# A change to a kernel

A Trainium2 kernel in raw Bass for eight cores. Each change is traced through the code before it is run; then its result is given, and at the end why.

## The inputs

From the reference program:

~~~python
kernel_name = 'mk_seq_preln_d1_jaxref_2048_523892'
def setup_inputs(seed: int = 0):
    np.random.seed(seed)
    _w = jnp.asarray
    def _L0_attn_setup():
        import jax, jax.numpy as jnp
        import numpy as np
        DIM = 2048
        N_HEAD = 16
        HEAD_DIM = DIM // N_HEAD
        key = jax.random.key(seed)
        k1, k2, k3 = jax.random.split(key, 3)
        B, N = (8, 4096)
        x = jax.random.normal(k1, (B, N, DIM), dtype=jnp.float32)
        w_qkv = jax.random.normal(k2, (3 * DIM, DIM), dtype=jnp.float32) * DIM ** (-0.5)
        w_proj = jax.random.normal(k3, (DIM, DIM), dtype=jnp.float32) * DIM ** (-0.5)
        return {'x': x, 'w_qkv': w_qkv, 'w_proj': w_proj}
    _L0_attn_in = _L0_attn_setup()
    def _L0_ffn_setup():
        import jax, jax.numpy as jnp
        import numpy as np
        LHS_BITS = 8
        RHS_BITS = 8
        def fake_quant(x, bits, axes):
            qmax = 2.0 ** (bits - 1) - 1.0
            amax = jnp.max(jnp.abs(x), axis=axes, keepdims=True)
            scale = jnp.where(amax > 0, amax / qmax, jnp.ones_like(amax))
            q = jnp.clip(jnp.round(x / scale), -qmax, qmax) * scale
            return x + jax.lax.stop_gradient(q - x)
        key = jax.random.key(seed)
        k1, k2, k3 = jax.random.split(key, 3)
        B, S, D, F = (4, 2048, 2048, 2048)
        x = jax.random.normal(k1, (B, S, D), dtype=jnp.float32)
        kernel = jax.random.normal(k2, (D, F), dtype=jnp.float32) * (1.0 / np.sqrt(D))
        bias = jax.random.normal(k3, (F,), dtype=jnp.float32) * 0.02
        return {'x': x, 'kernel': kernel, 'bias': bias}
    _L0_ffn_in = _L0_ffn_setup()
    _d = {
        "L0_attn_x": _L0_attn_in["x"],
        "L0_attn_w_qkv": _L0_attn_in["w_qkv"],
        "L0_attn_w_proj": _L0_attn_in["w_proj"],
        "L0_ffn_kernel": _L0_ffn_in["kernel"],
        "L0_ffn_bias": _L0_ffn_in["bias"],
    }
    _x0 = _d["L0_attn_x"]
    _d["L0_attn_x"] = jax.random.normal(jax.random.fold_in(jax.random.key(seed), 1), (1, 8192, 2048), dtype=_x0.dtype)
    del _x0
    return _d
~~~

## The kernel

This version passes the check below. Parts that the changes do not touch are left out, as marked.

~~~python
import numpy as np
import ml_dtypes
import concourse.bass as bass
import concourse.mybir as mybir
from concourse.bass_utils import run_bass_kernel_spmd
BF = ml_dtypes.bfloat16
F32 = mybir.dt.float32
BF16 = mybir.dt.bfloat16
F16 = mybir.dt.float16
I16 = mybir.dt.int16
I8 = mybir.dt.int8
AF = mybir.ActivationFunctionType
ALU = mybir.AluOpType
AX = mybir.AxisListType
NL, D, H, HD, E = 1024, 2048, 16, 128, 6144
NT, NC, NE, NG = 8, 16, 48, 32
SCALE = float(HD) ** -0.5
EPS = 1e-5
GUARD = 1e-30
Q = 1.0 / 127.0
MAGIC = 12582912.0
NW, NX = 6, 4
HEADE, SE0, NP = 4, 6, 18
TAILE = NE - SE0 - 2 * NP
VT = 6
JOBS = ([(e, 0) for e in range(HEADE)] + [(e, 1) for e in range(HEADE)]
# ... lines 27 to 29 left out
NJ = len(JOBS)
JIDX = {jb: j for j, jb in enumerate(JOBS)}
NH = 2 * SE0
NQ = NJ - TAILE
P0 = TAILE
Y0 = P0 + 32
NS = Y0 + 32
YORD = ([(k, u) for u in range(4) for k in range(2)]
        + [(k, u) for k in range(2, NT) for u in range(4)])
YIDX = {ku: y for y, ku in enumerate(YORD)}
L0, LP = P0 + 5, 6
LASTF = ((0, 2), (2, 3), (3, 4))
LASTC = ((1536, 1792), (1792, 2048), (0, 512), (512, 1024), (1024, 1536))
SLOTB = (0, 1, 5)
def _qbank(j):
    if j >= NQ:
        return SLOTB[(j - NQ) % 3]
    if j >= NH:
        return (j - NH) % 3
    return {8: 5, 9: 1, 10: 3, 11: 2}.get(j, j % 5)
QBANK = [_qbank(j) for j in range(NJ)]
QPREV = [max([i for i in range(j) if QBANK[i] == QBANK[j]], default=None)
         for j in range(NJ)]
def wslot(e):
    if e < NW:
        return e
    if e < NW + NX:
        return e
    return (e - NW - NX) % NW
def wcount(e):
    return 16 * (1 + sum(wslot(i) == wslot(e) for i in range(e)))
PSTEPS = [(0, 0), (5, 1), (9, 2), (15, 3), (19, 4)]
PANEL = {(29 * i + a) // 4: (i, k) for i in range(NC // 2) for a, k in PSTEPS}
SETS = ((0, 1, 2), (4, 3, 5))
ORDER = (1, 5, 6, 2, 7, 3, 4)
def prod(p, m):
    return 7 * p + ORDER.index(m) + 1
def build_program():
    nc = bass.Bass("TRN2", target_bir_lowering=False,
                   dynamic_dma_scratch_size=8192)
    d_xatt = nc.dram_tensor("x_att", [NL, D], F32, kind="ExternalInput").ap()
    d_xres = nc.dram_tensor("x_res", [NL, D], F32, kind="ExternalInput").ap()
    d_wqkv = nc.dram_tensor("wqkv", [128 * NE, D], F32, kind="ExternalInput").ap()
    d_wp = nc.dram_tensor("wp", [512, 8192], F32, kind="ExternalInput").ap()
    d_wk = nc.dram_tensor("wk", [D, D], F32, kind="ExternalInput").ap()
    d_bias = nc.dram_tensor("bias", [1, D], F32, kind="ExternalInput").ap()
    d_ident = nc.dram_tensor("ident", [128, 128], F16, kind="ExternalInput").ap()
    d_idb = nc.dram_tensor("idb", [128, 128], BF16, kind="ExternalInput").ap()
    d_neg = nc.dram_tensor("neg", [128, 128], BF16, kind="ExternalInput").ap()
    d_out = nc.dram_tensor("out", [NL, D], F32, kind="ExternalOutput").ap()
    d_kq = nc.dram_tensor("kq_spill", [512, 8192], I8).ap()
    d_ks = nc.dram_tensor("ks_spill", [1, D], F32).ap()
    d_bq = nc.dram_tensor("bq_spill", [1, D], F32).ap()
    BASE = 8448
    def A(name, shape, dt, offset):
        return nc.alloc_sbuf_tensor_at(name, shape, dt, offset=BASE + offset)
# ... lines 86 to 106 left out
    idb = A("idb", [128, 128], BF16, offset=210944)
    neg = A("neg", [128, 128], BF16, offset=211200)
    cols = A("cols", [128, 312], F32, offset=211456)
    xbuf = [A(f"xbuf{t}", [128, 2048], F32,
              offset=(131072 + 8192 * t) if t < 6 else (65536 + 8192 * (t - 6)))
            for t in range(NT)]
    abuf = [A(f"abuf{i}", [128, 2048], F16, offset=81920 + 4096 * i)
            for i in range(4)]
    wkf = [A(f"wkf{i}", [128, 2048], F32, offset=163840 + 8192 * i)
           for i in range(2)]
    kqr = [A(f"kqr{i}", [128, 2048], I8, offset=212704 + 2048 * i)
           for i in range(2)]
    bw = A("bw", [32, 256], F32, offset=65536)
    kM = A("kM", [128, 256], F32, offset=204800)
    kMT = A("kMT", [128, 256], F32, offset=205824)
    kE = A("kE", [128, 512], F32, offset=204800)
    kRow = A("kRow", [128, 512], F32, offset=206848)
    kSm = A("kSm", [128, 64], F32, offset=211200)
    hst = A("hst", [128, 256], F32, offset=204800)
    sT = qT
    xqT = A("xqT", [128, 16384], BF16, offset=32768)
    yI = A("yI", [128, 16384], I16, offset=32768)
    xr = A("xr", [128, 16384], F32, offset=65536)
    kq = [A(f"kq{u}", [128, 8192], BF16,
            offset=16384 if u == 0 else 131072 + 16384 * (u - 1))
          for u in range(4)]
    V8 = [A(f"V8{i}", [128, 2048], BF16, offset=4096 * i) for i in range(2)]
# ... lines 134 to 139 left out
    def cc(i, n=1):
        return cols[:, i:i + n]
    C_BN = [0, 24]
    C_BN2 = [48, 72]
    C_MV = [96 + 2 * t for t in range(8)]
    C_RS = [112 + t for t in range(8)]
    C_NB = [120 + t for t in range(8)]
    C_KA, C_KS, C_KR = 128, 129, 130
    C_NM = [164, 168]
    C_DEN = [180, 184]
    C_RD = [188, 192]
    C_MV2 = [196 + 2 * t for t in range(8)]
    C_NMU = [212 + t for t in range(8)]
    C_RS2 = [220 + t for t in range(8)]
    C_AM = [228 + t for t in range(8)]
    C_SC = [287 + t for t in range(8)]
    C_RR = [244 + t for t in range(8)]
    C_SX = [252 + t for t in range(8)]
    C_YM = [260, 262]
    C_SY = [268 + t for t in range(8)]
    C_RY = [276 + t for t in range(8)]
    C_EPS = 284
    C_NHALF = 285
    pF = [nc.alloc_psum_tensor(f"pF{i}", [128, 512], F32) for i in range(6)]
    pH = [nc.alloc_psum_tensor(f"pH{i}", [128, 1024], F16) for i in range(2)]
# ... lines 165 to 168 left out
    def S_(name):
        if name not in sems:
            sems[name] = nc.semaphore(name).__enter__()
            cnt[name] = 0
        return sems[name]
    def inc(instr, name, k=1):
        h = S_(name)
        instr.then_inc(h, k)
        cnt[name] += k
        return (name, cnt[name])
    def wt(eng, handle):
        eng.wait_ge(S_(handle[0]), handle[1])
    def xr_half(b, h):
        c0 = 8192 * h + 1024 * b
        return xr[:, c0:c0 + 1024]
    def xr_quarter(b, u):
        c0 = 8192 * (u // 2) + 1024 * b + 512 * (u % 2)
        return xr[:, c0:c0 + 512]
    def xr_cols(b, c0, c1):
        o = 8192 * (c0 // 1024) + 1024 * b + c0 % 1024
        return xr[:, o:o + c1 - c0]
    def xr_tile(b):
        return xr.rearrange("p (h b c) -> p b h c", h=2, b=8)[:, b, :, :]
    def y_int(k):
        return yI[:, 2048 * k:2048 * (k + 1)]
    def halves(tile):
        return tile.rearrange("p (h c) -> p h c", h=2)
    def qkv_dst(e, h):
        T = (qT, kT, vT)[e // 16]
        return T.rearrange("p (x i t) -> p i x t", x=512, i=16, t=2)[
            :, e % 16, 256 * h:256 * h + 256, :]
    def qkv_src(j):
        return pF[QBANK[j]][:, :].rearrange("p (x t) -> p x t", x=256, t=2)
    def at_dst(t, hb):
        n0 = 128 * (t % 4)
        return aT.rearrange("p (h c n) -> p h c n", h=2, c=NC)[
            :, t // 4, 8 * hb:8 * hb + 8, n0:n0 + 128]
    def piece_dst(t, i):
        n0 = 128 * (t % 4) + 32 * i
        return aT.rearrange("p (h c n) -> p h c n", h=2, c=NC)[:, 1, :, n0:n0 + 32]
    def piece_cols(t):
        c0 = 96 + 32 * (t - VT)
        m2 = hst[:, c0:c0 + 8].rearrange("p (i k) -> p i k", i=4)
        return c0, m2, hst[:, c0 + 8:c0 + 12], hst[:, c0 + 12:c0 + 16]
    def pair_cols(p):
        return SE0 + 2 * p, SE0 + 2 * p + 1
    def pair_scale(p):
        return SCALE if SE0 + 2 * p < 16 else 1.0
    def bank_src(i):
        return pF[i][:, :].rearrange("p (x t) -> p x t", x=256, t=2)
    def part_src(p):
        return part[p % 2].rearrange("p (x t) -> p x t", x=256, t=2)
    def w_half(p, i, h):
        return wqb[wslot(pair_cols(p)[i])][:, 1024 * h:1024 * (h + 1)]
    def wait_pair_loaded(eng, p):
        for e in pair_cols(p):
            eng.wait_ge(S_(f"wL{wslot(e)}"), wcount(e))
    def wait_job_evac(eng, j):
        if j % 2 == 0:
            eng.wait_ge(S_("qEvV"), j // 2 + 1)
        else:
            eng.wait_ge(S_("qEvS"), j // 2 + 1)
    with nc.Block() as blk:
        @blk.sync
        def _(sync):
            for t in range(NT):
                inc(sync.dma_start(xbuf[t][:, :],
                                   d_xatt[128 * t:128 * (t + 1), :]),
                    f"xL{t}", 16)
                if t == 0:
                    inc(sync.dma_start(ident[:, :], d_ident[:, :]), "cL", 16)
            sync.wait_ge(S_("qMM"), 8)
            inc(sync.dma_start(idb[:, :], d_idb[:, :]), "cI", 16)
            inc(sync.dma_start(wkf[0][:, :], d_wk[0:128, :]), "kL0", 16)
            inc(sync.dma_start(wkf[1][:, :], d_wk[128:256, :]), "kL1", 16)
            inc(sync.dma_start(bw[:, 0:64],
                               d_bias.rearrange("o (p c) -> (o p) c", p=32)),
                "bL", 16)
            for ft in range(NC):
                if ft == 3:
                    sync.wait_ge(S_("bQ"), 1)
                    inc(sync.dma_start(
                        d_bq.rearrange("o (p c) -> (o p) c", p=32), bw[:, 0:64]),
                        "bSt", 16)
                sync.wait_ge(S_("kQ"), ft + 1)
                if ft == NC - 2:
                    inc(sync.dma_start(neg[:, :], d_neg[:, :]), "cN", 16)
                if ft + 2 < NC:
                    inc(sync.dma_start(
                        wkf[ft % 2][:, :],
                        d_wk[128 * (ft + 2):128 * (ft + 3), :]),
                        f"kL{ft % 2}", 16)
                u, f4 = ft // 4, ft % 4
                inc(sync.dma_start(
                    d_kq[128 * u:128 * (u + 1), 2048 * f4:2048 * (f4 + 1)],
                    kqr[ft % 2][:, :]), f"kSp{ft % 2}", 16)
                if ft % 2 == 1:
                    inc(sync.dma_start(d_ks[:, 128 * (ft - 1):128 * (ft + 1)],
                                       kRow[0:1, 0:256]), "kRs", 16)
            def out_store(k):
                sync.wait_ge(S_("yR"), k + 1)
                if k == NT - 2:
                    sync.wait_ge(S_("yRg"), 1)
                inc(sync.dma_start(
                    d_out[128 * k:128 * (k + 1), :].rearrange(
                        "p (h c) -> p h c", h=2), xr_tile(k)), "oS", 16)
            sync.wait_ge(S_("tO"), NG)
            sync.wait_ge(S_("bSt"), 16)
            inc(sync.dma_start(bqb[:, :], d_bq.partition_broadcast(128)),
                "bqL", 16)
            sync.wait_ge(S_("kRs"), 8 * NC)
            inc(sync.dma_start(ksb[:, :], d_ks.partition_broadcast(128)),
                "ksL", 16)
            for k in range(NT - 1):
                out_store(k)
            k = NT - 1
            for i, (c0, c1) in enumerate(LASTC):
                sync.wait_ge(S_("yRq"), i + 1)
                inc(sync.dma_start(
                    d_out[128 * k:128 * (k + 1), c0:c1],
                    xr_cols(k, c0, c1)), "oS", 16)
            sync.wait_ge(S_("oS"), 16 * (NT + 4))
        @blk.gpsimd
        def _(g):
            def wq_load(e):
                inc(g.dma_start(wqb[wslot(e)][:, :],
                                d_wqkv[128 * e:128 * (e + 1), :]),
                    f"wL{wslot(e)}", 16)
            def wp_load(u, i):
                inc(g.dma_start(wpq[u][:, 2048 * i:2048 * (i + 1)],
                                d_wp[128 * u:128 * (u + 1),
                                     2048 * i:2048 * (i + 1)]),
                    f"wpL{u}", 16)
            def rstd(t):
                g.wait_ge(S_("aVar"), t + 1)
                h = inc(g.tensor_tensor(cc(C_RS[t]), cc(C_MV[t] + 1), cc(C_NHALF),
                                        ALU.pow), "aRs")
                if t < 4:
                    wt(g, h)
                    g.wait_ge(S_("aMu"), t + 1)
                    inc(g.tensor_tensor(cc(C_NB[t]), cc(C_NB[t]), cc(C_RS[t]),
                                        ALU.mult), "aRs")
            def rstd4(t):
                g.wait_ge(S_("aVar"), t + 1)
                _, m2, rs, nb = piece_cols(t)
                h = inc(g.tensor_tensor(rs, m2[:, :, 1],
                                        cc(C_NHALF).broadcast_to([128, 4]),
                                        ALU.pow), "aRs4")
                wt(g, h)
                inc(g.tensor_tensor(nb, m2[:, :, 0], rs, ALU.mult), "aRs4")
            def kq_load(u):
                if u == 0:
                    g.wait_ge(S_("kSp0"), 128)
                    g.wait_ge(S_("kSp1"), 128)
                    g.wait_ge(S_("qMM"), NJ)
                else:
                    g.wait_ge(S_("pMM"), 28 + u)
                inc(g.dma_start(kq[u][:, :], d_kq[128 * u:128 * (u + 1), :],
                                max_dma_last_dim=2048), f"kqL{u}", 16)
            g.wait_ge(S_("vNh"), 1)
            rstd(0)
            for e in range(NW):
                if e < 5:
                    g.wait_ge(S_(f"xL{e + 1}"), 16)
                wq_load(e)
                if e < 5:
# ... lines 335 to 340 left out
            for e in range(2):
                g.wait_ge(S_("qMM"), JIDX[(e, 1)] + 1)
                wq_load(e + NW + NX)
            for e in range(2, NW):
                g.wait_ge(S_("qMM"), JIDX[(e, 1)] + 1)
                wq_load(e + NW + NX)
            for p in range(2, NP):
                e = NW + NX + NW + 2 * (p - 2)
                if e < NE:
                    g.wait_ge(S_("sMM"), prod(p, 4))
                    wq_load(e)
                    wq_load(e + 1)
            g.wait_ge(S_("sMM"), prod(NP - 1, 5))
            wp_load(0, 0)
            wp_load(0, 1)
            g.wait_ge(S_("sMM"), prod(NP - 1, 6))
            wp_load(0, 2)
            wp_load(0, 3)
            g.wait_ge(S_("sMM"), prod(NP - 1, 4))
            for i in range(4):
                wp_load(1, i)
            g.wait_ge(S_("kQ"), NC - 1)
            wp_load(2, 0)
            wp_load(2, 1)
            g.wait_ge(S_("kQ"), NC)
            wp_load(2, 2)
            wp_load(2, 3)
            def norm(n):
                g.wait_ge(S_("vRc"), n + 1)
                e3 = Ebuf[n % 2].rearrange("p (j n) -> p j n", j=4)
                rb = cc(C_RD[n % 2], 4).unsqueeze(2).broadcast_to([128, 4, 128])
                inc(g.tensor_tensor(e3, e3, rb, ALU.mult), "gNm")
            for n in range(NG):
                norm(n)
                if n < 4:
                    g.wait_ge(S_("qMM"), JIDX[(NE - TAILE + n, 1)] + 1)
                    wp_load(3, n)
                if n == 16:
                    kq_load(0)
# ... lines 380 to 396 left out
        def _(s):
            def norm(t):
                s.wait_ge(S_("aRs"), 2 * t + 2)
                inc(s.activation(abuf[t % 4][:, :], xbuf[t][:, :], AF.Identity,
                                 bias=cc(C_NB[t]), scale=cc(C_RS[t])), "aN")
            def norm4(t):
                s.wait_ge(S_("aRs4"), 2 * (t - VT) + 2)
                s.wait_ge(S_("aT"), 2 * (t - 3))
                _, _, rs, nb = piece_cols(t)
                for i in range(4):
                    cs = slice(512 * i, 512 * (i + 1))
                    inc(s.activation(abuf[t % 4][:, cs], xbuf[t][:, cs], AF.Identity,
                                     bias=nb[:, i:i + 1], scale=rs[:, i:i + 1]), "aN4")
            def at_evac(t):
                s.wait_ge(S_("aT"), 2 * t + 2)
                src = pH[1][:, :].rearrange("p (c n) -> p c n", c=8)
                inc(s.copy(at_dst(t, 1), src), "aEvS")
            def q_evac(j):
                e, h = JOBS[j]
                s.wait_ge(S_("qMM"), j + 1)
                if e < 16:
                    inc(s.activation(qkv_dst(e, h), qkv_src(j), AF.Copy,
                                     scale=SCALE), "qEvS" if j % 2 else "qEvV")
                else:
                    inc(s.copy(qkv_dst(e, h), qkv_src(j)), "qEvS")
            def u_seed(p):
                b1, b2, _ = SETS[p % 2]
                s.wait_ge(S_("sMM"), prod(p, 1))
                if p >= 2:
                    s.wait_ge(S_("sC12"), p - 1)
                else:
                    wait_job_evac(s, (9, 10)[p])
                inc(s.copy(pF[b2][:, :], pF[b1][:, :]), "sU1")
            def m5_part(p):
                s.wait_ge(S_("sMM"), prod(p, 5))
                inc(s.activation(part[p % 2][:, :], pB[p % 2], AF.Copy,
                                 scale=pair_scale(p)), "sP5")
            def u2_seed(p):
                _, b2, b3 = SETS[p % 2]
                s.wait_ge(S_("sMM"), prod(p, 6))
                if p < 2:
                    wait_job_evac(s, (11, 8)[p])
                inc(s.copy(pF[b3][:, :], pF[b2][:, :]), "sU2")
            def c11(p):
                e1, _ = pair_cols(p)
                if e1 == 16:
                    s.wait_ge(S_("bSt"), 16)
                s.wait_ge(S_("sMM"), prod(p, 2))
                inc(s.activation(qkv_dst(e1, 0), bank_src(SETS[p % 2][0]), AF.Copy,
                                 scale=pair_scale(p)), "sC11")
            def u3_part(p):
                s.wait_ge(S_("sMM"), prod(p, 7))
                if p >= 1:
                    s.wait_ge(S_("sC22"), p)
                inc(s.activation(part2[:, :], pF[SETS[p % 2][2]][:, :], AF.Copy,
                                 scale=pair_scale(p)), "sU3")
            def c21(p):
                _, e2 = pair_cols(p)
                s.wait_ge(S_("sMM"), prod(p, 4))
                inc(s.activation(qkv_dst(e2, 0), bank_src(SETS[p % 2][2]), AF.Copy,
                                 scale=pair_scale(p)), "sC21")
            def exps(g):
                s.wait_ge(S_("vMx"), g + 1)
                if g >= 2:
                    s.wait_ge(S_("vTr"), g - 1)
                for j in range(4):
                    cs = slice(128 * j, 128 * (j + 1))
                    i = s.activation(Ebuf[g % 2][:, cs], pF[3 + g % 2][:, cs],
                                     AF.Exp, bias=cc(C_NM[g % 2] + j),
                                     accum_out=cc(C_DEN[g % 2] + j))
                inc(i, "sEx")
            def mask(g):
                if g == 0:
                    s.wait_ge(S_("cN"), 16)
                    s.wait_ge(S_("sC12"), NP)
                if g >= 2:
                    s.wait_ge(S_("sEx"), g - 1)
                inc(s.copy(pF[3 + g % 2].rearrange("p (j n) -> p j n", j=4),
                           neg[:, :].unsqueeze(1).broadcast_to([128, 4, 128])), "sMk")
            def xres_load(b):
                s.wait_ge(S_("tS"), 4 * b + 4)
                s.wait_ge(S_("vP"), 2 * b + 2)
                inc(s.dma_start(
                    xr_tile(b), d_xres[128 * b:128 * (b + 1), :].rearrange(
                        "p (h c) -> p h c", h=2)), f"xrL{b}", 16)
            def st_evac(g):
                s.wait_ge(S_("tO"), g + 1)
                inc(s.copy(sT[:, 512 * g:512 * (g + 1)], pF[2][:, :]), "sSt")
            def lt_evac(n):
                s.wait_ge(S_("lT"), n + 1)
                inc(s.copy(xqT[:, 1024 * n:1024 * (n + 1)], pL), "lE")
            def l_center(b, h):
                cs = slice(1024 * h, 1024 * (h + 1))
                if h == 0:
                    s.wait_ge(S_("lMu"), b + 1)
                    if b >= 1:
                        s.wait_ge(S_("lQ"), 2 * b)
                inc(s.activation(zb[:, cs], xr_half(b, h), AF.Identity,
                                 bias=cc(C_NMU[b])), "lC")
            def l_rstd(b):
                h = inc(s.activation(cc(C_RS2[b]), cc(C_MV2[b] + 1), AF.Ln,
                                     bias=cc(C_EPS)), "sS")
                wt(s, h)
                inc(s.activation(cc(C_RS2[b]), cc(C_RS2[b]), AF.Exp,
                                 scale=-0.5), "lRs")
            def l_round(b, h):
                cs = slice(1024 * h, 1024 * (h + 1))
                if h == 0:
                    s.wait_ge(S_("lR"), b + 1)
                inc(s.activation(zb[:, cs], zb[:, cs], AF.Copy,
                                 bias=MAGIC, scale=cc(C_RR[b])), "lZ")
            def y_round(k):
                s.wait_ge(S_("yS"), k + 1)
                inc(s.activation(y_int(k), tt[k % 3][:, :], AF.Relu,
                                 scale=cc(C_RY[k])), "yZ")
# ... lines 512 to 574 left out
        def _(v):
# ... lines 576 to 590 left out
            def norm(t):
                v.wait_ge(S_("aRs"), t + 5)
                v.wait_ge(S_("aT"), 2 * (t - 3))
                inc(v.tensor_scalar(abuf[t % 4][:, :], xbuf[t][:, :], cc(C_MV[t]),
                                    cc(C_RS[t]), ALU.subtract, ALU.mult), "aN")
# ... lines 596 to 625 left out
            def x_transp(t):
                for i in range(4):
                    v.wait_ge(S_("aN4"), 4 * (t - VT) + i + 1)
                    inc(v.transpose(piece_dst(t, i),
                                    abuf[t % 4][:, 512 * i:512 * (i + 1)]), "aTd")
            def at_evac(t, both=False):
                v.wait_ge(S_("aT"), 2 * t + 1)
                src = pH[0][:, :].rearrange("p (c n) -> p c n", c=8)
                inc(v.tensor_copy(at_dst(t, 0), src), "aEvV")
                if both:
                    v.wait_ge(S_("aT"), 2 * t + 2)
                    src = pH[1][:, :].rearrange("p (c n) -> p c n", c=8)
                    inc(v.tensor_copy(at_dst(t, 1), src), "aEvS")
            def q_evac(j):
                e, h = JOBS[j]
                v.wait_ge(S_("qMM"), j + 1)
                if e < 16:
                    inc(v.tensor_scalar(qkv_dst(e, h), qkv_src(j), SCALE, None,
                                        ALU.mult), "qEvV")
                else:
                    inc(v.tensor_copy(qkv_dst(e, h), qkv_src(j)), "qEvV")
            def scale_of(amax, sc, rc, name):
                h = inc(v.tensor_scalar(sc, amax, Q, GUARD, ALU.mult, ALU.max),
                        "vS")
                wt(v, h)
                return inc(v.reciprocal(rc, sc), name)
            def bias_quant():
                hz = inc(v.memset(bw[:, 64:256], 0.0), "vS")
                v.wait_ge(S_("bL"), 16)
                wt(v, hz)
                h = inc(v.reduce_max(bw[:, 64:65], bw[:, 0:64], AX.X,
                                     apply_absolute_value=True), "vS")
                wt(v, h)
                h = inc(v.transpose(bw[:, 96:128], bw[:, 64:96]), "vS")
                wt(v, h)
                h = inc(v.reduce_max(bw[0:1, 192:193], bw[0:1, 96:128], AX.X), "vS")
                wt(v, h)
                h = scale_of(bw[0:1, 192:193], bw[0:1, 193:194], bw[0:1, 194:195],
                             "vS")
                wt(v, h)
                h0 = inc(v.tensor_copy(bw[0:1, 128:160],
                                       bw[0:1, 194:195].broadcast_to([1, 32])), "vS")
                h1 = inc(v.tensor_copy(bw[0:1, 160:192],
                                       bw[0:1, 193:194].broadcast_to([1, 32])), "vS")
                wt(v, h0)
                wt(v, h1)
                h = inc(v.transpose(bw[:, 64:128], bw[:, 128:192]), "vS")
                wt(v, h)
                h = inc(v.tensor_scalar(bw[:, 0:64], bw[:, 0:64], bw[:, 64:65], MAGIC,
                                        ALU.mult, ALU.add), "vS")
                wt(v, h)
                inc(v.tensor_scalar(bw[:, 0:64], bw[:, 0:64], MAGIC, bw[:, 96:97],
                                    ALU.subtract, ALU.mult), "bQ")
            def k_max(ft):
                v.wait_ge(S_(f"kL{ft % 2}"), 16 * (ft // 2 + 1))
                c0 = 128 * (ft % 2)
                w3 = wkf[ft % 2].rearrange("p (c n) -> p n c", c=NC)
                return inc(v.reduce_max(kM[:, c0:c0 + 128], w3, AX.X,
                                        apply_absolute_value=True), "vS")
            def k_scale(i, h0, h1):
                wt(v, h0)
                wt(v, h1)
                h = inc(v.transpose(kMT[:, :], kM[:, :]), "vS")
                wt(v, h)
                h = inc(v.tensor_reduce(
                    kSm[:, 0:8], kMT.rearrange("p (j n) -> p j n", j=8), AX.X,
                    ALU.max), "vS")
                wt(v, h)
                for q in range(1, 4):
                    h = inc(v.tensor_copy(kSm[0:32, 8 * q:8 * q + 8],
                                          kSm[32 * q:32 * q + 32, 0:8]), "vS")
                wt(v, h)
                h = inc(v.tensor_reduce(
                    kSm[0:32, 32:40],
                    kSm[0:32, 0:32].rearrange("p (q j) -> p j q", q=4), AX.X,
                    ALU.max), "vS")
                wt(v, h)
                h = inc(v.tensor_scalar(kSm[0:32, 40:48], kSm[0:32, 32:40], Q,
                                        GUARD, ALU.mult, ALU.max), "vS")
                wt(v, h)
                h = inc(v.reciprocal(kSm[0:32, 48:56], kSm[0:32, 40:48]), "vS")
                wt(v, h)
                for q in range(1, 4):
                    h = inc(v.tensor_copy(kSm[32 * q:32 * q + 32, 40:56],
                                          kSm[0:32, 40:56]), "vS")
                wt(v, h)
                h = inc(v.tensor_copy(
                    kE.rearrange("p (j n) -> p j n", j=16),
                    kSm[:, 40:56].unsqueeze(2).broadcast_to([128, 16, 32])),
                    "vS")
                wt(v, h)
                if i >= 1:
                    v.wait_ge(S_("kRs"), 16 * i)
                return inc(v.transpose(kRow[:, :], kE[:, :]), "vS")
            def k_quant(ft, h):
                wt(v, h)
                if ft >= 2:
                    v.wait_ge(S_(f"kSp{ft % 2}"), 16 * (ft // 2))
                c0 = 256 + 128 * (ft % 2)
                rb = kRow[:, c0:c0 + 128].unsqueeze(1).broadcast_to([128, NC, 128])
                inc(v.tensor_tensor(kqr[ft % 2].rearrange("p (c n) -> p c n", c=NC),
                                    wkf[ft % 2].rearrange("p (c n) -> p c n", c=NC),
                                    rb, ALU.mult), "kQ")
            kh = {}
            def panel(spot):
                if spot not in PANEL:
                    return
                i, k = PANEL[spot]
                if k < 2:
                    kh[k] = k_max(2 * i + k)
                elif k == 2:
                    kh[2] = k_scale(i, kh[0], kh[1])
                else:
                    k_quant(2 * i + k - 3, kh[2])
            def x_sum(m):
                a11, a21, a12, a22 = (aT[:, 4096 * i:4096 * (i + 1)]
                                      for i in range(4))
                if m == 2:
                    v.wait_ge(S_("vSx"), 1)
                elif m == 4:
                    v.wait_ge(S_("vSx"), 2)
                elif m == 3:
                    v.wait_ge(S_("qMM"), NH)
                    v.wait_ge(S_("vSx"), 3)
                out, i0, i1 = {
                    1: (tA[1][:, :], a12, a11),
                    2: (tA[2][:, :], a22, tA[1][:, :]),
                    4: (tA[4][:, :], a21, tA[2][:, :]),
                    3: (a12, a22, a12)}[m]
                inc(v.tensor_tensor(out, i0, i1, ALU.subtract), "vSx")
            def x_back():
                a12, a22 = (aT[:, 4096 * i:4096 * (i + 1)] for i in (2, 3))
                v.wait_ge(S_("sMM"), prod(NP - 1, 7))
                inc(v.tensor_tensor(a12, a22, a12, ALU.subtract), "vXb")
            def w_sum(p, m):
                a11, a12 = w_half(p, 0, 0), w_half(p, 0, 1)
                a21, a22 = w_half(p, 1, 0), w_half(p, 1, 1)
                if m == 0:
                    wait_pair_loaded(v, p)
                elif m == 1:
                    v.wait_ge(S_("wS"), 4 * p + 1)
                elif m == 3:
                    v.wait_ge(S_("wS"), 4 * p + 2)
                if p >= 1:
                    v.wait_ge(S_("sMM"), prod(p - 1, (5, 6, 7, 3)[m]))
                i0, i1, op = ((a21, a22, ALU.add),
                              (wS[0][:, :], a11, ALU.subtract),
                              (a11, a21, ALU.subtract),
                              (a12, wS[1][:, :], ALU.subtract))[m]
                inc(v.tensor_tensor(wS[m][:, :], i0, i1, op), "wS")
            def c22(p):
                e1, e2 = pair_cols(p)
                if e1 == 16:
                    v.wait_ge(S_("bSt"), 16)
                v.wait_ge(S_("sMM"), prod(p, 5))
                v.wait_ge(S_("sU3"), p + 1)
                inc(v.scalar_tensor_tensor(
                    qkv_dst(e2, 1), pB[p % 2].rearrange(
                        "p (x t) -> p x t", x=256, t=2), pair_scale(p),
                    part2.rearrange("p (x t) -> p x t", x=256, t=2),
                    ALU.mult, ALU.add), "sC22")
            def c12(p):
                e1, _ = pair_cols(p)
                v.wait_ge(S_("sMM"), prod(p, 3))
                v.wait_ge(S_("sP5"), p + 1)
                inc(v.scalar_tensor_tensor(
                    qkv_dst(e1, 1), bank_src(SETS[p % 2][1]), pair_scale(p),
                    part_src(p), ALU.mult, ALU.add), "sC12")
            def row_max(g):
                v.wait_ge(S_("tS"), g + 1)
                inc(v.tensor_reduce(
                    cc(C_NM[g % 2], 4),
                    pF[3 + g % 2].rearrange("p (j n) -> p j n", j=4), AX.X,
                    ALU.max, negate=True), "vMx")
            def a_recip(g):
                v.wait_ge(S_("sEx"), g + 1)
                if g >= 2:
                    v.wait_ge(S_("gNm"), g - 1)
                inc(v.reciprocal(cc(C_RD[g % 2], 4), cc(C_DEN[g % 2], 4)),
                    "vRc")
            def a_transp(g):
                v.wait_ge(S_("gNm"), g + 1)
                if g == 0:
                    v.wait_ge(S_("kRs"), 8 * NC)
                if g >= 2:
                    v.wait_ge(S_("tO"), g - 1)
                inc(v.transpose(aTT[g % 2][:, :], Ebuf[g % 2][:, :]), "vTr")
            def v8_evac(m):
                v.wait_ge(S_("vP"), m + 1)
                if m >= 4:
                    v.wait_ge(S_("tO"), 2 * m - 6)
                inc(v.tensor_copy(
                    V8[(m // 2) % 2][:, 1024 * (m % 2):1024 * (m % 2) + 1024],
                    pV), "vE")
            def p_evac(b, u):
                v.wait_ge(S_("pMM"), 4 * b + u + 1)
                if u == 0:
                    v.wait_ge(S_(f"xrL{b}"), 16)
                xq4 = xr_quarter(b, u)
                h = inc(v.tensor_tensor(xq4, pF[SLOTB[(P0 + 4 * b + u) % 3]][:, :], xq4,
                                        ALU.add), "pEv")
                wt(v, h)
                return inc(v.bn_stats(cc(C_BN2[b % 2] + 6 * u, 6), xq4), "vS")
            def l_mean(b, h):
                wt(v, h)
                h = inc(v.bn_aggr(cc(C_MV2[b], 2), cc(C_BN2[b % 2], 24)), "vS")
                wt(v, h)
                inc(v.tensor_scalar(cc(C_NMU[b]), cc(C_MV2[b]), -1.0, None,
                                    ALU.mult), "lMu")
            def l_max(b, h):
                cs = slice(1024 * h, 1024 * (h + 1))
                v.wait_ge(S_("lC"), 2 * b + h + 1)
                return inc(v.reduce_max(cc(C_AM[b] + 8 * h), zb[:, cs], AX.X,
                                        apply_absolute_value=True), "vS")
            def l_scale(b, h0, h1):
                wt(v, h0)
                wt(v, h1)
# ... lines 843 to 849 left out
            def l_quant(b, h):
                cs = slice(1024 * h, 1024 * (h + 1))
                v.wait_ge(S_("lZ"), 2 * b + h + 1)
                if b >= 1:
                    v.wait_ge(S_("lT"), 2 * b - 1 + h)
                inc(v.tensor_scalar(qx[:, cs], zb[:, cs], MAGIC, None,
                                    ALU.subtract), "lQ")
# ... lines 857 to 867 left out
            def y_bias(h, cs):
                wt(v, h)
                t7 = tt[(NT - 1) % 3][:, cs]
                return inc(v.tensor_tensor(t7, t7, bqb[:, cs], ALU.add), "vS")
            def y_scale(k):
                v.wait_ge(S_("yB"), YIDX[(k, 3)] + 1)
                h = inc(v.reduce_max(cc(C_YM[k % 2]), tt[k % 3][:, :], AX.X),
                        "vS")
                wt(v, h)
                scale_of(cc(C_YM[k % 2]), cc(C_SY[k]), cc(C_RY[k]), "yS")
            def y_add_half(k):
                v.wait_ge(S_("yZ"), k + 1)
                h0 = xr_half(k, 0)
                inc(v.scalar_tensor_tensor(h0, y_int(k)[:, 0:1024], cc(C_SY[k]), h0,
                                           ALU.mult, ALU.add), "yR")
            def y_add(k):
                v.wait_ge(S_("yZ"), k + 1)
                inc(v.scalar_tensor_tensor(xr_tile(k), halves(y_int(k)),
                                           cc(C_SY[k]), xr_tile(k), ALU.mult,
                                           ALU.add), "yR")
# ... lines 888 to 909 left out
            v.wait_ge(S_("qEvV"), 2)
            for j in range(4, NH, 2):
                q_evac(j)
                if j >= 6:
                    x_sum({6: 1, 8: 2, 10: 4}[j])
# ... lines 915 to 918 left out
            w_sum(0, 2)
            w_sum(0, 3)
            for p in range(NP):
                if p + 1 < NP:
                    w_sum(p + 1, 0)
                    w_sum(p + 1, 1)
                panel(3 * p)
                c22(p)
                if p + 1 < NP:
                    w_sum(p + 1, 2)
                panel(3 * p + 1)
                if p == 1:
                    bias_quant()
                elif p == NP - 1:
                    x_back()
                c12(p)
                if p + 1 < NP:
                    w_sum(p + 1, 3)
                panel(3 * p + 2)
            for j in range(NH, NQ):
                if j % 2 == 0:
                    q_evac(j)
                panel(3 * NP + j - NH)
            for sl in range(NS + 1):
                if sl < NG:
                    row_max(sl)
                if 1 <= sl <= NG:
                    a_transp(sl - 1)
                f = sl - 1
                if 0 <= f < TAILE and (NQ + f) % 2 == 0:
                    q_evac(NQ + f)
                if P0 <= f < Y0:
                    b, u = (f - P0) // 4, (f - P0) % 4
# ... lines 952 to 1027 left out
        def _(tn):
            def a_transpose(t):
                tn.wait_ge(S_("aN"), t + 1)
                for hb in range(2):
                    if t >= 1:
                        tn.wait_ge(S_("aEvV" if hb == 0 else "aEvS"), t)
                    for j in range(8):
                        c = 8 * hb + j
# ... lines 1036 to 1039 left out
            def q_part(j, c0, c1):
                e, h = JOBS[j]
                if c0 == 0:
# ... lines 1043 to 1046 left out
                    if j == NH:
                        tn.wait_ge(S_("sC11"), NP - 1)
                    elif j == NH + 1:
                        tn.wait_ge(S_("sC12"), NP - 1)
                    elif j == NH + 2:
                        tn.wait_ge(S_("sC21"), NP - 1)
                    elif j == NQ:
                        tn.wait_ge(S_("vXb"), 1)
                    elif j == NQ + 2:
                        tn.wait_ge(S_("sC21"), NP)
                for c in range(c0, c1):
                    mm = tn.matmul(pF[QBANK[j]][:, :],
# ... lines 1059 to 1132 left out
            def scores(g):
                if g == 0:
                    tn.wait_ge(S_("qEvV"), NQ // 2)
                    tn.wait_ge(S_("qEvS"), NQ // 2)
                    tn.wait_ge(S_("sC11"), NP)
                    tn.wait_ge(S_("sC21"), NP)
                if g == 16:
                    tn.wait_ge(S_("qEvV"), NJ // 2)
                    tn.wait_ge(S_("qEvS"), NJ // 2)
                    tn.wait_ge(S_("sC12"), NP)
                    tn.wait_ge(S_("sC22"), NP)
                tn.wait_ge(S_("sMk"), g + 1)
                for j in range(4):
# ... lines 1146 to 1150 left out
            def v_transpose(m):
                if m == 0:
                    tn.wait_ge(S_("cI"), 16)
                    tn.wait_ge(S_("sC22"), NP)
                else:
                    tn.wait_ge(S_("vE"), m)
# ... lines 1157 to 1161 left out
            def l_transpose(n):
                tn.wait_ge(S_("lQ"), n + 1)
                if n >= 1:
                    tn.wait_ge(S_("lE"), n)
                for j in range(8):
                    c0 = 1024 * (n % 2) + 128 * j
                    tr = tn.transpose(pL[:, 128 * j:128 * (j + 1)],
                                      qx[:, c0:c0 + 128], idb[:, :])
                inc(tr, "lT")
# ... lines 1171 to 1183 left out
            def p_part(b, u, c0, c1):
                f = P0 + 4 * b + u
                if c0 == 0:
# ... lines 1187 to 1190 left out
                    if f - 3 < P0:
                        wait_job_evac(tn, NQ + f - 3)
                    else:
                        tn.wait_ge(S_("pEv"), f - 3 - P0 + 1)
# ... lines 1195 to 1245 left out
            def warm(n):
                for i in range(n):
                    tn.matmul(pF[5][:, :], aTT[0][:, 0:128], aTT[0][:, :],
                              start=True, stop=True)
# ... lines 1250 to 1310 left out
_CACHE = {}
# ... lines 1312 to 1328 left out
    neg = m.astype(BF)
# ... lines 1330 to 1354 left out
def kernel(L0_attn_x, L0_attn_w_qkv, L0_attn_w_proj, L0_ffn_kernel, L0_ffn_bias):
    in_maps, rows_all = _host_inputs(L0_attn_x, L0_attn_w_qkv, L0_attn_w_proj,
                                     L0_ffn_kernel, L0_ffn_bias)
    if "p" not in _CACHE:
        _CACHE["p"] = build_program()
    res = run_bass_kernel_spmd(_CACHE["p"], in_maps, core_ids=list(range(8)))
    out = np.empty((1, 8192, 2048), dtype=np.float32)
    for k in range(8):
        out[0, rows_all[k]] = res.results[k]["out"]
    return out
~~~

## The check

Each version is built for the chip and then run in the instruction-level simulator with its race detector on. The run must end, and the outputs must be finite and agree with the reference within bounds. A version can fail by a data race, a semaphore race, a deadlock, NaN or inf, wrong values, a read of memory that it has not written, or a refusal by the build. The simulator fills memory that was never written with NaN and refuses most reads of bytes that still belong to an earlier tile. The race detector takes semaphore waits and drains, with what follows from them, as order. Queue order serves between TensorE's matmuls and transposes, except in the row-tile case below; on another engine it does not order a compute instruction's write after an earlier compute instruction's read, whatever the distance. It also counts as data races, when nothing orders them, two engines on one PSUM bank and 32-partition quadrant, reads included; two matmuls from different row tiles of one tiling mode into one bank and quadrant; and two Pool instructions in which different Q7 cores both read or both write the same 16 partitions, the cores being counted from each operand's start partition. A wait on an engine's compute instruction covers its earlier compute instructions. Most reads of SBUF or PSUM bytes last written under another tensor's name are refused, padding included.

## Change 1, to the kernel above

~~~diff
--- before.py
+++ after.py
@@ -58,8 +58,9 @@
     return (e - NW - NX) % NW
 def wcount(e):
     return 16 * (1 + sum(wslot(i) == wslot(e) for i in range(e)))
-PSTEPS = [(0, 0), (5, 1), (9, 2), (15, 3), (19, 4)]
-PANEL = {(29 * i + a) // 4: (i, k) for i in range(NC // 2) for a, k in PSTEPS}
+BP = 3
+KMAX = {i + (i >= BP): i for i in range(NC)}
+KQUANT = {p + 1: i for p, i in KMAX.items()}
 SETS = ((0, 1, 2), (4, 3, 5))
 ORDER = (1, 5, 6, 2, 7, 3, 4)
 def prod(p, m):
@@ -117,11 +118,13 @@
     kqr = [A(f"kqr{i}", [128, 2048], I8, offset=212704 + 2048 * i)
            for i in range(2)]
     bw = A("bw", [32, 256], F32, offset=65536)
-    kM = A("kM", [128, 256], F32, offset=204800)
-    kMT = A("kMT", [128, 256], F32, offset=205824)
-    kE = A("kE", [128, 512], F32, offset=204800)
-    kRow = A("kRow", [128, 512], F32, offset=206848)
-    kSm = A("kSm", [128, 64], F32, offset=211200)
+    kM = A("kM", [128, 128], F32, offset=204800)
+    kMT = A("kMT", [128, 128], F32, offset=205312)
+    kE = A("kE", [128, 128], F32, offset=205824)
+    kRow = [A(f"kRow{i}", [128, 128], F32, offset=206848 + 512 * i)
+            for i in range(2)]
+    kRec = A("kRec", [128, 128], F32, offset=207872)
+    kSm = A("kSm", [128, 32], F32, offset=208384)
     hst = A("hst", [128, 256], F32, offset=204800)
     sT = qT
     xqT = A("xqT", [128, 16384], BF16, offset=32768)
@@ -237,22 +240,22 @@
                     f"xL{t}", 16)
                 if t == 0:
                     inc(sync.dma_start(ident[:, :], d_ident[:, :]), "cL", 16)
+            sync.wait_ge(S_("aN"), 6)
+            inc(sync.dma_start(wkf[0][:, :], d_wk[0:128, :]), "kL0", 16)
+            inc(sync.dma_start(wkf[1][:, :], d_wk[128:256, :]), "kL1", 16)
             sync.wait_ge(S_("qMM"), 8)
             inc(sync.dma_start(idb[:, :], d_idb[:, :]), "cI", 16)
-            inc(sync.dma_start(wkf[0][:, :], d_wk[0:128, :]), "kL0", 16)
-            inc(sync.dma_start(wkf[1][:, :], d_wk[128:256, :]), "kL1", 16)
+            inc(sync.dma_start(neg[:, :], d_neg[:, :]), "cN", 16)
             inc(sync.dma_start(bw[:, 0:64],
                                d_bias.rearrange("o (p c) -> (o p) c", p=32)),
                 "bL", 16)
             for ft in range(NC):
-                if ft == 3:
+                if ft == BP:
                     sync.wait_ge(S_("bQ"), 1)
                     inc(sync.dma_start(
                         d_bq.rearrange("o (p c) -> (o p) c", p=32), bw[:, 0:64]),
                         "bSt", 16)
                 sync.wait_ge(S_("kQ"), ft + 1)
-                if ft == NC - 2:
-                    inc(sync.dma_start(neg[:, :], d_neg[:, :]), "cN", 16)
                 if ft + 2 < NC:
                     inc(sync.dma_start(
                         wkf[ft % 2][:, :],
@@ -262,9 +265,8 @@
                 inc(sync.dma_start(
                     d_kq[128 * u:128 * (u + 1), 2048 * f4:2048 * (f4 + 1)],
                     kqr[ft % 2][:, :]), f"kSp{ft % 2}", 16)
-                if ft % 2 == 1:
-                    inc(sync.dma_start(d_ks[:, 128 * (ft - 1):128 * (ft + 1)],
-                                       kRow[0:1, 0:256]), "kRs", 16)
+                inc(sync.dma_start(d_ks[:, 128 * ft:128 * (ft + 1)],
+                                   kRow[ft % 2][0:1, :]), "kRs", 16)
             def out_store(k):
                 sync.wait_ge(S_("yR"), k + 1)
                 if k == NT - 2:
@@ -276,7 +278,7 @@
             sync.wait_ge(S_("bSt"), 16)
             inc(sync.dma_start(bqb[:, :], d_bq.partition_broadcast(128)),
                 "bqL", 16)
-            sync.wait_ge(S_("kRs"), 8 * NC)
+            sync.wait_ge(S_("kRs"), 16 * NC)
             inc(sync.dma_start(ksb[:, :], d_ks.partition_broadcast(128)),
                 "ksL", 16)
             for k in range(NT - 1):
@@ -325,6 +327,31 @@
                     g.wait_ge(S_("pMM"), 28 + u)
                 inc(g.dma_start(kq[u][:, :], d_kq[128 * u:128 * (u + 1), :],
                                 max_dma_last_dim=2048), f"kqL{u}", 16)
+            def k_chain(i):
+                g.wait_ge(S_("kA"), i + 1)
+                for q in range(1, 4):
+                    h = inc(g.tensor_copy(kSm[0:32, 4 * q:4 * q + 4],
+                                          kSm[32 * q:32 * q + 32, 0:4]), "gC")
+                wt(g, h)
+                for j in range(4):
+                    h = inc(g.tensor_scalar(
+                        kSm[0:32, 16 + j:17 + j], kSm[0:32, j:j + 1],
+                        kSm[0:32, 4 + j:5 + j], kSm[0:32, 8 + j:9 + j],
+                        ALU.max, ALU.max), "gC")
+                wt(g, h)
+                for j in range(4):
+                    h = inc(g.tensor_scalar(
+                        kSm[0:32, 24 + j:25 + j], kSm[0:32, 16 + j:17 + j],
+                        kSm[0:32, 12 + j:13 + j], GUARD, ALU.max, ALU.max), "gC")
+                wt(g, h)
+                h = inc(g.tensor_scalar(kSm[0:32, 28:32], kSm[0:32, 24:28], Q,
+                                        GUARD, ALU.mult, ALU.max), "gC")
+                wt(g, h)
+                for q in range(4):
+                    c = g.tensor_copy(
+                        kE[32 * q:32 * q + 32, :].rearrange("p (j n) -> p j n", j=4),
+                        kSm[0:32, 28:32].unsqueeze(2).broadcast_to([32, 4, 32]))
+                inc(c, "kE")
             g.wait_ge(S_("vNh"), 1)
             rstd(0)
             for e in range(NW):
@@ -344,12 +371,22 @@
             for e in range(2, NW):
                 g.wait_ge(S_("qMM"), JIDX[(e, 1)] + 1)
                 wq_load(e + NW + NX)
-            for p in range(2, NP):
+            for p in range(NP):
+                if p in KMAX:
+                    k_chain(KMAX[p])
+                if p < 2:
+                    continue
                 e = NW + NX + NW + 2 * (p - 2)
                 if e < NE:
                     g.wait_ge(S_("sMM"), prod(p, 4))
                     wq_load(e)
                     wq_load(e + 1)
+            g.wait_ge(S_("kQ"), NC - 1)
+            wp_load(2, 0)
+            wp_load(2, 1)
+            g.wait_ge(S_("kQ"), NC)
+            wp_load(2, 2)
+            wp_load(2, 3)
             g.wait_ge(S_("sMM"), prod(NP - 1, 5))
             wp_load(0, 0)
             wp_load(0, 1)
@@ -359,12 +396,6 @@
             g.wait_ge(S_("sMM"), prod(NP - 1, 4))
             for i in range(4):
                 wp_load(1, i)
-            g.wait_ge(S_("kQ"), NC - 1)
-            wp_load(2, 0)
-            wp_load(2, 1)
-            g.wait_ge(S_("kQ"), NC)
-            wp_load(2, 2)
-            wp_load(2, 3)
             def norm(n):
                 g.wait_ge(S_("vRc"), n + 1)
                 e3 = Ebuf[n % 2].rearrange("p (j n) -> p j n", j=4)
@@ -678,65 +709,29 @@
                                     ALU.subtract, ALU.mult), "bQ")
             def k_max(ft):
                 v.wait_ge(S_(f"kL{ft % 2}"), 16 * (ft // 2 + 1))
-                c0 = 128 * (ft % 2)
                 w3 = wkf[ft % 2].rearrange("p (c n) -> p n c", c=NC)
-                return inc(v.reduce_max(kM[:, c0:c0 + 128], w3, AX.X,
-                                        apply_absolute_value=True), "vS")
-            def k_scale(i, h0, h1):
-                wt(v, h0)
-                wt(v, h1)
+                h = inc(v.reduce_max(kM[:, :], w3, AX.X,
+                                     apply_absolute_value=True), "vS")
+                wt(v, h)
                 h = inc(v.transpose(kMT[:, :], kM[:, :]), "vS")
                 wt(v, h)
-                h = inc(v.tensor_reduce(
-                    kSm[:, 0:8], kMT.rearrange("p (j n) -> p j n", j=8), AX.X,
-                    ALU.max), "vS")
-                wt(v, h)
-                for q in range(1, 4):
-                    h = inc(v.tensor_copy(kSm[0:32, 8 * q:8 * q + 8],
-                                          kSm[32 * q:32 * q + 32, 0:8]), "vS")
-                wt(v, h)
-                h = inc(v.tensor_reduce(
-                    kSm[0:32, 32:40],
-                    kSm[0:32, 0:32].rearrange("p (q j) -> p j q", q=4), AX.X,
-                    ALU.max), "vS")
-                wt(v, h)
-                h = inc(v.tensor_scalar(kSm[0:32, 40:48], kSm[0:32, 32:40], Q,
-                                        GUARD, ALU.mult, ALU.max), "vS")
-                wt(v, h)
-                h = inc(v.reciprocal(kSm[0:32, 48:56], kSm[0:32, 40:48]), "vS")
-                wt(v, h)
-                for q in range(1, 4):
-                    h = inc(v.tensor_copy(kSm[32 * q:32 * q + 32, 40:56],
-                                          kSm[0:32, 40:56]), "vS")
-                wt(v, h)
-                h = inc(v.tensor_copy(
-                    kE.rearrange("p (j n) -> p j n", j=16),
-                    kSm[:, 40:56].unsqueeze(2).broadcast_to([128, 16, 32])),
-                    "vS")
-                wt(v, h)
-                if i >= 1:
-                    v.wait_ge(S_("kRs"), 16 * i)
-                return inc(v.transpose(kRow[:, :], kE[:, :]), "vS")
-            def k_quant(ft, h):
+                inc(v.tensor_reduce(
+                    kSm[:, 0:4], kMT.rearrange("p (j n) -> p j n", j=4), AX.X,
+                    ALU.max), "kA")
+            def k_quant(ft):
+                v.wait_ge(S_("kE"), ft + 1)
+                if ft >= 2:
+                    v.wait_ge(S_("kRs"), 16 * (ft - 1))
+                h = inc(v.transpose(kRow[ft % 2][:, :], kE[:, :]), "vS")
+                wt(v, h)
+                h = inc(v.reciprocal(kRec[:, :], kRow[ft % 2][:, :]), "vS")
                 wt(v, h)
                 if ft >= 2:
                     v.wait_ge(S_(f"kSp{ft % 2}"), 16 * (ft // 2))
-                c0 = 256 + 128 * (ft % 2)
-                rb = kRow[:, c0:c0 + 128].unsqueeze(1).broadcast_to([128, NC, 128])
+                rb = kRec[:, :].unsqueeze(1).broadcast_to([128, NC, 128])
                 inc(v.tensor_tensor(kqr[ft % 2].rearrange("p (c n) -> p c n", c=NC),
                                     wkf[ft % 2].rearrange("p (c n) -> p c n", c=NC),
                                     rb, ALU.mult), "kQ")
-            kh = {}
-            def panel(spot):
-                if spot not in PANEL:
-                    return
-                i, k = PANEL[spot]
-                if k < 2:
-                    kh[k] = k_max(2 * i + k)
-                elif k == 2:
-                    kh[2] = k_scale(i, kh[0], kh[1])
-                else:
-                    k_quant(2 * i + k - 3, kh[2])
             def x_sum(m):
                 a11, a21, a12, a22 = (aT[:, 4096 * i:4096 * (i + 1)]
                                       for i in range(4))
@@ -806,7 +801,7 @@
             def a_transp(g):
                 v.wait_ge(S_("gNm"), g + 1)
                 if g == 0:
-                    v.wait_ge(S_("kRs"), 8 * NC)
+                    v.wait_ge(S_("kRs"), 16 * NC)
                 if g >= 2:
                     v.wait_ge(S_("tO"), g - 1)
                 inc(v.transpose(aTT[g % 2][:, :], Ebuf[g % 2][:, :]), "vTr")
@@ -922,23 +917,24 @@
                 if p + 1 < NP:
                     w_sum(p + 1, 0)
                     w_sum(p + 1, 1)
-                panel(3 * p)
+                else:
+                    k_quant(KQUANT[p])
                 c22(p)
                 if p + 1 < NP:
                     w_sum(p + 1, 2)
-                panel(3 * p + 1)
-                if p == 1:
-                    bias_quant()
-                elif p == NP - 1:
+                else:
                     x_back()
                 c12(p)
                 if p + 1 < NP:
                     w_sum(p + 1, 3)
-                panel(3 * p + 2)
-            for j in range(NH, NQ):
-                if j % 2 == 0:
-                    q_evac(j)
-                panel(3 * NP + j - NH)
+                    if p in KQUANT:
+                        k_quant(KQUANT[p])
+                if p in KMAX:
+                    k_max(KMAX[p])
+                if p == BP:
+                    bias_quant()
+            for j in range(NH, NQ, 2):
+                q_evac(j)
             for sl in range(NS + 1):
                 if sl < NG:
                     row_max(sl)
~~~

### Trace

1. The hunks, in order.
 - The PSTEPS/PANEL table becomes `BP = 3`, `KMAX` and `KQUANT`.
 - The k scratch is re-laid: kM 204800, kMT 205312, kE 205824, two kRow buffers at 206848 and 207360, kRec 207872, kSm 208384 (moved off 211200).
 - On sync, the wkf loads move from qMM>=8 to aN>=6 and the neg load moves up to qMM>=8. The bias store moves from ft 3 to BP, the same number. The kRow store goes from one per pair to one per panel, all on kRs. The final wait is `16 * NC`.
 - Pool gains `k_chain` (semaphores gC, kA, kE), called in the pair loop; wp_load(2) moves ahead of wp_load(0).
 - On VectorE, k_scale is split between `k_max`, `k_chain` and `k_quant`; a_transp(0) waits kRs 256; the pair loop is rescheduled and bias_quant moves from p=1 to p=3.

2. Schedule. KMAX = {0:0, 1:1, 2:2, 4:3, 5:4, ..., 16:15}. KQUANT = {1:0, 2:1, 3:2, 5:3, ..., 17:15}. With NP=18, p=17 takes the `else` branch and runs k_quant(15); p=1..16 run k_quant after w_sum(p+1,3), before k_max of the same p. All 16 panels appear once, in order.

3. Space. The new scratch spans 204800 to 208512. The old scratch reached 208896 (kRow 206848+2048), plus 211200 to 211456 under neg. Nothing grows, and neg's bytes at 211200 no longer hold kSm, so an early neg load does not meet kSm.

4. Does kMT at 205312 collide with hst (204800 to 205824)? Tile 7's hst columns start at c0=128, byte 205312. They are read by Pool rstd4 and ScalarE norm4. VectorE's x_transp waits aN4 for all four pieces, and norm4 waits aRs4, so those reads precede k_max(0) at p=0. kM, kMT and kE are fully written before being read under their own names. Closed.

5. wkf0/1 at 163840 and 172032 lie on xbuf4 and xbuf5. Are those reads over at aN>=6? The printed increments are one per norm: ScalarE's for t<4 (`2 * t + 2`) and VectorE's for t=4 and 5 (`t + 5` gives 9 and 10). Tiles 6 and 7 use aN4. Six is therefore the total, which needs both readers. The stats bodies are left out, but norm waits aRs, which follows aVar. Closed as far as printed.

6. Is there a deadlock across Pool, VectorE and sync? Pool at p=2 runs k_chain(2), needing kA>=3 from VectorE's end of p=2. It then loads e=16,17 for pair 5, which VectorE first wants in w_sum(5,0) at p=4. In general Pool's p loads pair p+3, wanted at VectorE p+2. k_quant(2) at p=3 needs kE>=3, already supplied. Sync at ft=3 waits bQ, set at VectorE p=3 after kQ 3. c11(5) and c22(5) (e1=16) wait bSt, whose store needs only bQ. k_max(3) needs kL1>=32, loaded after kQ 2. wp_load(2) needs kQ 15 and 16, given at p=16 and p=17 from kE 15 and 16. No cycle.

7. Operands and local hazards of k_chain. Three copies move kSm[32q:32q+32, 0:4] to columns 4q of partitions 0 to 31; later steps take pointer scalars in SBUF at partitions 0 to 31. Each dependent step follows `wt(g, h)`, which covers earlier Pool instructions. Counted from the operands' starts, every instruction uses cores 0 and 1, so no two cores share these partitions here.
 Reuse of kSm[:, 28:32] by the next chain is ordered: VectorE's k_max(i+1) comes after k_quant(i), which waited kE, and Pool then waits kA. kE's reuse closes the same way, with the transpose covered by later vS waits. kRec's previous read by tensor_tensor is covered by the `wt(v, h)` in the following k_max.

8. Arithmetic. VectorE transposes 32×32 blocks, so kSm[32a+r, j] holds block a's maximum for column 32j+r. The four a-values are max-combined, scaled by Q, spread over kE and transposed so every kRow row holds scale[32j+r]. The stored row is the scale and kRec its reciprocal. The values agree with the old meaning.

9. kRow reuse: what does the kRs wait prove? The writer is
 `v.wait_ge(S_("kRs"), 16 * (ft - 1))` then `v.transpose(kRow[ft % 2][:, :], kE[:, :])`.
 The reader is sync's `inc(sync.dma_start(d_ks[...], kRow[ft % 2][0:1, :]), "kRs", 16)`, issued after `kQ >= ft + 1`.
 Take ft=2. The wait is kRs>=16, meant to show that store 0 has left kRow[0]. Store 0 issues after kQ 1 (k_quant(0), p=1). Store 1 issues after kQ 2 (k_quant(1), p=2). k_quant(2) is at p=3, so store 1 may already be in flight with store 0.

10. Does anything make store 1 wait for store 0? On sync, between the two stores lie `sync.wait_ge(S_("kQ"), 2)`, a wkf load and a kqr store. None waits kRs. k_quant(1) skips its kRs and kSp waits because ft<2. Its kE>=2 comes from kA 2, from k_max(1), which waits only kL1>=16. No path carries store 0's completion into the issue of store 1.

11. Do two stores on one queue complete in order? The Trainium skill's DMA page says completion is not FIFO per issuing engine. It adds that the engines, or the sequencer for unused engines, post the sixteen increments separately, so two DMAs in flight on one semaphore let an intermediate threshold pass before the earlier has landed. Here part of store 1's 16 can supply what store 0 has not posted; the wait for 16 can be met by either. The transpose may then overwrite kRow[0] under store 0's read.

12. Does it recur? At ft=9 the wait is kRs>=128 for stores 0 to 7, while store 8 may have been issued. k_quant(8) only waited 112, so stores 7 and 8 can overlap. At ft=15 the wait is 224 with 15 stores possibly issued. Every ft from 2 to 15 has this form.

13. How did the old wait differ? k_scale(i) waited 16*i with exactly i stores issued by then, as pair i's store needs kQ of 2i+2. Its threshold was the full total of issued increments. The kSp waits remain such totals: two semaphores by parity, and k_quant(ft) waits for every store issued so far on its parity. The closing waits for 16*NC in sync and a_transp are totals too and are unambiguous.

14. Remaining: kSp waits and kL loads are unchanged in form; the wp_load(2) halves still follow the last reads of wkf0 (kQ 15) and wkf1 (kQ 16).

15. Weighing. The layout, arithmetic and cross-engine chain hold. The one fault is the shared kRs semaphore: one store per panel with a wait one store behind the newest. It is first met at k_quant(2). The missing ordering is present on every schedule, though whether bytes are damaged depends on timing. The consequence under the check is an ambiguous wait first, with the kRow overwrite as its data-side companion. The forecast is a semaphore race on kRs.

Verdict before the run: it fails with a semaphore race (chance of passing: 7 in 100).

### Result

The version failed with a semaphore race.

~~~text
SemaphoreRace: DVE (I-1901) waits for semaphore $118 kRs >= 16, which can be met by SP (I-142) (incremented it to 16) and also by SP (I-146) (incremented it to 32): on hardware the wait may pass after either.
~~~

## Trying a fix

Steps 9 to 11 already found this. I-1901 is the DVE wait `kRs >= 16` in `k_quant(2)`; I-142 and I-146 are SP's `kRow` stores 0 and 1. Semaphores by parity make each threshold the total issued; waiting on SP between stores would hold its later DMAs too.

~~~diff
--- before.py
+++ after.py
@@ -267,5 +267,5 @@
                     kqr[ft % 2][:, :]), f"kSp{ft % 2}", 16)
                 inc(sync.dma_start(d_ks[:, 128 * ft:128 * (ft + 1)],
-                                   kRow[ft % 2][0:1, :]), "kRs", 16)
+                                   kRow[ft % 2][0:1, :]), f"kRs{ft % 2}", 16)
             def out_store(k):
                 sync.wait_ge(S_("yR"), k + 1)
@@ -279,5 +279,6 @@
             inc(sync.dma_start(bqb[:, :], d_bq.partition_broadcast(128)),
                 "bqL", 16)
-            sync.wait_ge(S_("kRs"), 16 * NC)
+            sync.wait_ge(S_("kRs0"), 8 * NC)
+            sync.wait_ge(S_("kRs1"), 8 * NC)
             inc(sync.dma_start(ksb[:, :], d_ks.partition_broadcast(128)),
                 "ksL", 16)
@@ -722,5 +723,5 @@
                 v.wait_ge(S_("kE"), ft + 1)
                 if ft >= 2:
-                    v.wait_ge(S_("kRs"), 16 * (ft - 1))
+                    v.wait_ge(S_(f"kRs{ft % 2}"), 16 * (ft // 2))
                 h = inc(v.transpose(kRow[ft % 2][:, :], kE[:, :]), "vS")
                 wt(v, h)
@@ -802,5 +803,6 @@
                 v.wait_ge(S_("gNm"), g + 1)
                 if g == 0:
-                    v.wait_ge(S_("kRs"), 16 * NC)
+                    v.wait_ge(S_("kRs0"), 8 * NC)
+                    v.wait_ge(S_("kRs1"), 8 * NC)
                 if g >= 2:
                     v.wait_ge(S_("tO"), g - 1)
~~~

Before `k_quant(ft)` exactly `ft // 2` stores of its parity have been issued, since store `ft` needs its `kQ`. Each wait is therefore a full total. Eight stores per parity give 128, which both closing waits ask. One more semaphore is used. A `kRs` wait in a left-out line would hang, though the change altered only the printed ones. A hidden fault in the new Pool chain or the early loads is the remaining risk; the orders traced there hold. Chance of passing: 87 in 100.

The patched version passed the check.

The pass confirms that the split waits end the race and that this schedule ends with agreeing outputs; the patched version was not run on a chip. It cures the fault with no excess order: the other parity's newest store may still overlap, and one more semaphore is used. The forecast's "exactly `ft // 2` stores of its parity have been issued" should read at most; the wait then requires them all. No other printed place needs mending.

## Why change 1 failed

The rule that decides the case is the one on the Trainium skill's DMA page: another transfer in flight on the same semaphore can fill the count before the given transfer has landed. When the wait counts a DMA's increments, an increment that it does not count is safe only when it is ordered after the wait or after the increments that the wait counts; store 1's increments are ordered after neither.

Before the change, `k_scale(i)` asked for `16 * i` when no more than i stores could have been issued, so the shared semaphore was enough.

On a chip the early pass could let the transpose overwrite kRow[0] while store 0 reads it, spoiling the stored scales; not run.

The trace in hindsight. Steps 9 to 11 decided it, and the run named the wait that they had singled out. Step 13 rightly finds the passing kernel protected, though its "exactly i stores issued by then" should read at most i, since nothing makes VectorE reach the wait after the last of them was issued.

Step 7 holds: with the cores counted from each operand's start partition, every 32-partition operand of `k_chain`, the `kSm[32 * q:32 * q + 32, 0:4]` reads and the `kE[32 * q:32 * q + 32, :]` writes included, is worked by cores 0 and 1, and each 16-partition block always falls to the same core. Step 2 is loose where it says that p=1..16 run k_quant: p=4 is not in KQUANT and runs none, as the dictionary it prints shows; nothing later rests on that.

Steps 5 and 4 rested partly on left-out stats code; the patched version's pass supports them in the simulator.

To carry over. When a paired store is split into one store per alternating buffer, recheck each reuse wait: every increment on its semaphore that the wait does not count must be ordered after the wait or after the increments that it counts. If a newer store's increments are ordered after neither, giving each buffer its own semaphore is one cure.
